# A change to a kernel

A Trainium2 kernel in raw Bass. Each change is traced through the code before it is run; then its result is given, and at the end why.

## The inputs

From the reference program:

~~~python
kernel_name = 'mk_metaformer_d1_conv_nhwc256_391ef7'
~~~

The reference program's inputs, by name, type and shape:

~~~text
x: float32 [4, 64, 64, 256]
L0_ffn_W_gat: float32 [256, 16]
L0_ffn_att_src: float32 [4, 4]
L0_ffn_att_dst: float32 [4, 4]
L0_ffn_b_gat: float32 [16]
L0_ffn_ln_gamma: float32 [16]
L0_ffn_ln_beta: float32 [16]
L0_ffn_W1: float32 [4, 256, 512]
L0_ffn_b1: float32 [4, 512]
L0_ffn_W2: float32 [4, 512, 256]
L0_ffn_b2: float32 [4, 256]
L0_ffn_edge_index: int32 [2, 1048576]
~~~

## The kernel

This version passes the check below. Parts that the changes do not touch are left out, as marked.

~~~python
import numpy as np
import concourse.bass as bass
from concourse import mybir
F32 = mybir.dt.float32
BF16 = mybir.dt.bfloat16
I32 = mybir.dt.int32
ALU = mybir.AluOpType
ACT = mybir.ActivationFunctionType
AX = mybir.AxisListType
P = 128
IMAGES, SIDE, D = 4, 64, 256
M = SIDE * SIDE
TOKENS = IMAGES * M
TILES = TOKENS // P
PAIRS = TILES // 2
PAIRS_OF_IMAGE = M // P // 2
DC = D // P
BANK = 512
CORR_CHUNKS = M // BANK
EXPERTS, HEADS, HID = 4, 4, 512
HC = HID // P
GAT = HEADS * EXPERTS
TAB = HEADS + GAT + HEADS
LN_C_EPS, LN_T_EPS, LN_G_EPS = 1e-6, 1e-5, 1e-5
EDGES = 1048576
ECOLS = EDGES // P
ECHUNK = 512
EQ = 4
CHUNK = EQ * P
MAX_CHUNKS = EDGES // CHUNK + TILES
CHUNK_COLS = (MAX_CHUNKS + 8 + P - 1) // P
# ... lines 32 to 35 left out
MASKED = -1.0e30
SUPER = P
GROUPS = SUPER // 4
# ... lines 39 to 46 stand in the diff
C_BEFORE = C_WINDOW + 2 * P - 1
C_PICK = C_BEFORE + 3 * GROUPS
C_LIFT = C_PICK + GROUPS
C_ALL = C_LIFT + 1
C_NET = C_ALL
WIRES = P
# ... lines 53 to 67 left out
    for at in range(0, WIRES, 2 * p):
# ... lines 69 to 74 left out
TICKS = len(GROUP_STAGES) + 1
# ... lines 76 to 95 left out
def shape_constants():
    c = np.zeros((P, C_TOTAL), np.float32)
    r = np.arange(P)
# ... lines 99 to 105 stand in the diff
    c[:, C_BEFORE:C_BEFORE + 3 * GROUPS] = r[:, None] < 4 * (np.arange(3 * GROUPS) % GROUPS)[None, :]
    g = r[:3 * GROUPS]
# ... lines 108 to 145 left out
class Tally:
    def __init__(self, engine, sem, base=0):
        self.engine, self.sem, self.base, self.n = engine, sem, base, 0
    def mark(self, instruction):
        self.n += 1
        return instruction.then_inc(self.sem, 1)
    def wait(self):
        self.engine.wait_ge(self.sem, self.base + self.n)
    def then(self, instruction):
        self.mark(instruction)
        self.wait()
class Buffers:
    pass
def build(nc, x, w_gat, att_src, att_dst, b_gat, ln_gamma, ln_beta, w1, b1, w2, b2, edges, consts, out):
    sb = nc.alloc_sbuf_tensor
    sem = nc.alloc_semaphore
    def scratch(name, shape, dt=F32):
        return nc.dram_tensor(name, shape, dt, kind="Internal").ap()
    settled = [sem(f"settled_{e}") for e in ("vector", "gpsimd", "sync", "tensor")]
    xnt_d = scratch("xnt_d", [P, DC, TOKENS])
    hk_d = scratch("hk_d", [P, DC, TOKENS])
    x2_d = scratch("x2_d", [TILES, P, D])
    y_d = scratch("y_d", [TILES, P, EXPERTS * D])
    table_d = scratch("table_d", [TOKENS, TAB])
# ... lines 170 to 172 left out
    chunk_tile_d = scratch("chunk_tile_d", [CHUNK_COLS, P], I32)
    loops_d = scratch("loops_d", [1, 2], I32)
# ... lines 175 to 184 stand in the diff
    cst = sb("cst", [P, C_ALL], F32)
    net = sb("net", [P, TICKS, WIRES], F32)
# ... lines 187 to 193 stand in the diff
    psum = nc.alloc_psum_tensor("psum", [P, 8, BANK], F32)
    ident = cst[:, C_IDENT:C_IDENT + P]
    ones = cst[:, C_ONES:C_ONES + P]
    iota = cst[:, C_IOTA:C_IOTA + P]
    def carve(first, shape, dt=F32):
        n = int(np.prod(shape))
        width = n if dt in (F32, I32) else n // 2
        v = arena[:, first:first + width]
        if dt is not F32:
            v = v.bitcast(dt)
        if len(shape) == 2:
            return v.rearrange("p (a b) -> p a b", a=shape[0])
        if len(shape) == 3:
            return v.rearrange("p (a b c) -> p a b c", a=shape[0], b=shape[1])
        return v
    b = Buffers()
    b.arena, b.att_dst, b.att_src, b.b1, b.b1s, b.b2 = (
        arena, att_dst, att_src, b1, b1s, b2)
    b.b2s, b.b_gat, b.carve, b.chunk_tile_d, b.consts, b.counts = (
        b2s, b_gat, carve, chunk_tile_d, consts, counts)
    b.cst, b.edges, b.eps, b.gat, b.gathered_d, b.ident = (
        cst, edges, eps, gat, gathered_d, ident)
    b.iota, b.iota_bf, b.ln_beta, b.ln_gamma, b.loops_d, b.ones = (
        iota, iota_bf, ln_beta, ln_gamma, loops_d, ones)
    b.ones_bf, b.order_bf, b.out_t, b.place_d, b.psum, b.rank_bf = (
        ones_bf, order_bf, out_t, place_d, psum, rank_bf)
    b.sb, b.sem, b.settled, b.sorted_d, b.table_d, b.w1 = (
        sb, sem, settled, sorted_d, table_d, w1)
    b.w1s, b.w2, b.w2s, b.w_gat, b.words_d, b.wtab = (
# ... lines 223 to 229 stand in the diff
    segment_max(nc, b)
# ... lines 231 to 233 left out
def prepare(nc, b):
    sem, carve, psum = b.sem, b.carve, b.psum
    const_in, weight_in = sem("const_in"), sem("weight_in")
    consts_cast = sem("consts_cast")
# ... lines 238 to 243 left out
    xt_out = [sem(f"xt_out{s}") for s in range(2)]
# ... lines 245 to 252 stand in the diff
    hi4 = carve(at + 3072, [ECHUNK], I32)
# ... lines 254 to 259 stand in the diff
    xn = [carve(at + 8704 + 1024 * s, [4, D]) for s in range(2)]
    xt = [b.xnt[:, :, s * 512:s * 512 + 512] for s in range(2)]
# ... lines 262 to 277 left out
    with nc.Block() as block:
        @block.sync
        def _(sp):
            sp.dma_start(b.cst[:], b.consts[:, 0:C_ALL]).then_inc(const_in, 16)
            sp.dma_start(b.net[:].rearrange("p t w -> p (t w)"), b.consts[:, C_NET:]).then_inc(const_in, 16)
            for n, v in enumerate((b.att_src.rearrange("h e -> (h e)"), b.att_dst.rearrange("h e -> (h e)"), b.b_gat,
                                   b.ln_gamma, b.ln_beta)):
                sp.dma_start(b.gat[:, n, :], v.rearrange("(o k) -> o k", o=1).broadcast_to([P, GAT])).then_inc(
# ... lines 286 to 288 left out
            with sp.Fori(0, N_E) as i:
                for s in range(2):
                    sp.wait_ge(edges_read, (i * 2 + s) if s == 0 else i * 2)
                    col = (i * 2 + s) * ECHUNK
# ... lines 293 to 300 stand in the diff
            for s in range(2):
                sp.dma_start(xs[s], x_q[s]).then_inc(x_in[s], 16)
            with sp.Fori(0, N_X) as i:
                for s in range(2):
                    sp.wait_ge(turned_copied, i * 2 + s + 1)
                    tok = (i * 2 + s) * 512
                    sp.dma_start(b.xnt_d[:, :, bass.ds(tok, 512)], xt[s]).then_inc(xt_out[s], 16)
                    sp.dma_start(b.hk_d[:, :, bass.ds(tok, 512)], ht[s]).then_inc(xt_out[s], 16)
# ... lines 309 to 315 stand in the diff
                sp.wait_ge(x_in[s], 16 * (N_X + 1))
        @block.vector
        def _(dve):
            t = Tally(dve, dve_step)
            nc.vector.memset(b.eps[:, 0:1], LN_C_EPS)
            nc.vector.memset(b.eps[:, 1:2], LN_T_EPS)
# ... lines 322 to 340 stand in the diff
                    t = Tally(dve, dve_step, base=k * STEPS + base)
# ... lines 342 to 354 stand in the diff
                        cols = slice(u * 64, u * 64 + 64)
                        nc.vector.tensor_tensor(hot16[h], hi4[:, cols].unsqueeze(2).broadcast_to([P, 64, 16]),
                                                b.iota[:, 0:16].unsqueeze(1).broadcast_to([P, 64, 16]), ALU.is_equal)
                        nc.vector.tensor_tensor(hot8[h], lo3[:, cols].unsqueeze(2).broadcast_to([P, 64, 8]),
                                                     b.iota[:, 0:8].unsqueeze(1).broadcast_to([P, 64, 8]),
                                                     ALU.is_equal).then_inc(hot_ready, 1)
                    dve.wait_ge(hot_used, (k + 1) * SUBS)
                    dve.wait_ge(edges_read, k)
                    nc.vector.tensor_tensor(b.counts[:], b.counts[:], psum[:, 0, 0:64], ALU.add).then_inc(
# ... lines 364 to 366 left out
            with dve.Fori(0, N_X) as i:
                for s in range(2):
# ... lines 369 to 374 left out
                    dve.sem_inc(b.settled[0], 1)
# ... lines 376 to 378 left out
                    nc.vector.tensor_scalar(var, mv[:, s, :, 1], LN_C_EPS, None, ALU.add).then_inc(stats_ready, 1)
# ... lines 380 to 414 left out
        def _(act):
# ... lines 416 to 419 left out
            with act.Fori(0, N_E) as i:
                for s in range(2):
                    k = i * 2 + s
                    act.wait_ge(words_made, k + 1)
                    act.dma_start(b.words_d[:, bass.ds(k * ECHUNK, ECHUNK)], words[:, s, :]).then_inc(word_out[s], 16)
            with act.Fori(0, N_X) as i:
                for s in range(2):
# ... lines 427 to 431 left out
                    for c in range(DC):
                        nc.scalar.activation(xt[s][:, c, :], psum[:, xt_bank[s][c], :], ACT.Copy)
                        last = nc.scalar.activation(ht[s][:, c, :], psum[:, ht_bank[s][c], :], ACT.Copy)
# ... lines 435 to 447 stand in the diff
    digits = carve(at + 3392, [2, P], BF16)
# ... lines 449 to 457 left out
    loops_i = carve(at + 3018, [2], I32)
# ... lines 459 to 470 stand in the diff
    place_made, small_made = sem("place_made"), sem("small_made")
    hot_ready, count_ready, count_copied, base_sum_ready, carry_sum_ready, carry_ready = (
        sem("rank_hot_ready"), sem("count_ready"), sem("count_copied"), sem("base_sum_ready"),
# ... lines 474 to 483 stand in the diff
                                    b.cst[:, C_FOLD:C_FOLD + 16].unsqueeze(2).broadcast_to([P, 16, 8]),
                                    ALU.mult).then_inc(fold_ready, 1)
# ... lines 486 to 491 left out
            nc.vector.tensor_scalar(carry[:, 0, :], starts, float(CHUNK), None, ALU.mult).then_inc(base_ready, 1)
# ... lines 493 to 498 left out
            t.then(nc.vector.tensor_tensor(before, ends.unsqueeze(1).broadcast_to([P, CHUNK_COLS, P]),
                                           b.cst[:, C_CID:C_CID + CHUNK_COLS].unsqueeze(2).broadcast_to(
                                               [P, CHUNK_COLS, P]), ALU.is_le))
            t.then(nc.vector.tensor_reduce(tile_f, before, AX.X, ALU.add))
# ... lines 503 to 513 stand in the diff
                    dve.wait_ge(base_sum_ready, k + 1)
                    t = Tally(dve, digit_step, base=k * 5)
                    t.then(nc.vector.tensor_copy(base_i[0:3 * GROUPS, :], psum[0:3 * GROUPS, 6, 0:P]))
                    for d in range(3):
                        r = slice(d * GROUPS, (d + 1) * GROUPS)
                        t.then(nc.vector.tensor_scalar(digit_i[r, :], base_i[r, :], 8 * d, 255,
                                                       ALU.logical_shift_right, ALU.bitwise_and))
# ... lines 521 to 530 stand in the diff
                t.then(nc.vector.tensor_scalar(over, v, BIG, 2.0 * BIG, ALU.is_lt, ALU.mult))
                if n >= 2:
                    dve.wait_ge(place_out[n % 2], 16)
# ... lines 534 to 539 stand in the diff
            nc.tensor.matmul(psum[:, 0, 0:P], b.ones, spread.rearrange("p a c -> p (a c)"), start=True,
                             stop=True).then_inc(totals_ready, 1)
            pe.wait_ge(base_ready, 1)
            def count(slot, g, bank):
                for j in range(4 * g, 4 * g + 4):
# ... lines 545 to 550 stand in the diff
                nc.tensor.matmul(psum[0:3 * GROUPS, 6, 0:P], lies_before, count_bf, start=True, stop=False)
                nc.tensor.matmul(psum[0:3 * GROUPS, 6, 0:P], b.ones[0:1, 0:3 * GROUPS], carry[0:1, s, :], start=False,
# ... lines 553 to 556 left out
            def ranks(k, s, first):
                bases(k, s)
                pe.wait_ge(digit_step, (k + 1) * 5)
                for g in range(GROUPS):
                    hs = hot[s][:, 4 * g:4 * g + 4, :]
                    out = psum[:, g % 4, :]
                    if not first or g >= 4:
                        pe.wait_ge(rank_used, k * GROUPS + (g - 3) if g >= 3 else k * GROUPS - (3 - g))
# ... lines 565 to 567 left out
                    for q in range(3):
                        nc.tensor.matmul(out[:, (q + 1) * P:], b.ones_bf[:],
# ... lines 570 to 596 stand in the diff
            with nc.allow_non_contiguous_dma("a few words"):
                sp.dma_start(b.chunk_tile_d.rearrange("q p -> p q"), tile_i).then_inc(small_out, 16)
            sp.dma_start(b.loops_d[:, :], loops_i[0:1, :]).then_inc(small_out, 16)
            for n in range(4):
                sp.wait_ge(place_made, n + 1)
                sp.dma_start(b.place_d[:, n * quarter:(n + 1) * quarter], place_i[:, n % 2, :]).then_inc(
# ... lines 603 to 606 left out
def pool_rows(nc, b):
    sem, carve, psum, sb = b.sem, b.carve, b.psum, b.sb
# ... lines 609 to 624 left out
    var = sb("var", [P, 2], F32)
    rs = sb("rs", [P, 2], F32)
# ... lines 627 to 633 stand in the diff
    carried = [sem(f"carried{g}") for g in range(2)]
    picked, resid_in, x2_ready, x2_out = sem("picked"), sem("resid_in"), sem("x2_ready"), sem("x2_out")
# ... lines 636 to 650 left out
    STEPS = 8
# ... lines 652 to 657 left out
        at = [min(PER_PAIR * n // FRONT_STEPS, PER_PAIR) for n in (step, step + 1)]
        return [divmod(n, TICKS) for n in range(*at)]
    with nc.Block() as block:
        @block.sync
        def _(sp):
            def load_rows(i):
                sp.dma_start(rows[:], b.xnt_d[:, :, bass.ds(i * (2 * P), 2 * P)]).then_inc(rows_in, 16)
# ... lines 665 to 677 left out
                sp.wait_ge(tn_ready, i + 1)
                sp.dma_start(x2[:], of(x_p, nxt)).then_inc(resid_in, 16)
# ... lines 680 to 685 stand in the diff
            for image in range(1, IMAGES + 1):
                first = PAIRS_OF_IMAGE * (image - 1) - 3 + (image > 1)
# ... lines 688 to 691 left out
                if image < IMAGES:
# ... lines 693 to 695 left out
                    sp.dma_start(b.xnt[:], b.hk_d[:, :, image * M:(image + 1) * M]).then_inc(hk_in, 16)
# ... lines 697 to 704 left out
        def _(pe):
            def front(i, j, t):
                if j == 0 and t == 0:
                    pe.wait_ge(hk_in, (i // PAIRS_OF_IMAGE + 1) * 16)
                    pe.wait_ge(rows_in, (i + 1) * 16)
                for s in range(SLOTS):
                    before = j * TICKS + t
# ... lines 712 to 716 left out
                    flat = z[s][:].rearrange("p n q -> p (n q)")
# ... lines 718 to 748 left out
            def table(i):
# ... lines 750 to 766 left out
            def down(i, e):
                pe.wait_ge(gelu_ready, (i * EXPERTS + (e + 1)) * HC)
# ... lines 769 to 792 left out
            for j in range(ROUNDS):
# ... lines 794 to 799 stand in the diff
            period(PAIRS - 1, False, True)
# ... lines 801 to 806 left out
        def _(dve):
            def residual(i):
# ... lines 809 to 816 left out
                dve.sem_inc(b.settled[0], 1)
# ... lines 818 to 859 left out
        def _(act):
            def front(i, j, t):
                for s in range(SLOTS):
                    act.wait_ge(fe_ready[s], i * PER_PAIR + (j * TICKS + t + 1))
                    bank = psum[:, 2 * s:2 * s + 2, :]
                    flat = z[s][:].rearrange("p n q -> p (n q)").rearrange("p (n q) -> p n q", n=2)
                    if t == 0:
                        last = nc.scalar.activation(flat, bank, ACT.Abs, bias=b.cst[:, C_LIFT:C_LIFT + 1],
                                                    scale=1.0 / D)
                    elif t < TICKS - 1:
                        last = nc.scalar.activation(flat, bank, ACT.Abs)
                    else:
# ... lines 872 to 875 left out
                        last = nc.scalar.activation(fresh_v[:, :, at:at + UNIT_GROUPS * WIRES], bank, ACT.Copy,
                                                    bias=-1.0)
# ... lines 878 to 896 left out
            def table(i):
# ... lines 898 to 962 left out
        def _(pool):
            per_sem = SCAT // SCAT_SEMS
            with pool.Fori(0, ECOLS // SCAT // 2) as i:
                for s in range(2):
# ... lines 967 to 973 left out
                    pool.sem_inc(b.settled[1], 1)
# ... lines 975 to 979 left out
            for k in range(SCAT_SEMS):
                pool.wait_ge(scattered[k], ECOLS // SCAT_SEMS * 16)
# ... lines 982 to 987 left out
def segment_max(nc, b):
    sem, carve, psum = b.sem, b.carve, b.psum
    table = carve(0, [TILES, TAB])
    top = carve(TILES * TAB, [TILES, HEADS])
    at = TILES * (TAB + HEADS)
# ... lines 993 to 997 left out
    low = [carve(at + 16 * s + 8, [EQ], I32) for s in range(2)]
    best = [carve(at + 16 * s + 12, [HEADS]) for s in range(2)]
# ... lines 1000 to 1005 stand in the diff
    source_ready, spread_ready, turned, best_ready, dve_step = (
        sem("source_ready"), sem("spread_ready"), sem("max_turned"), sem("best_ready"), sem("dve_step_max"))
# ... lines 1008 to 1011 left out
    with nc.Block() as block:
        @block.sync
        def _(sp):
            sp.dma_start(tiles_i[0:1, :], b.chunk_tile_d.rearrange("q p -> (q p)").rearrange("(o k) -> o k", o=1)
# ... lines 1016 to 1024 stand in the diff
                    sp.wait_ge(source_ready, i * 2 + (s + 1))
                    sp.dma_start(word[s], chunk(sorted_c, i * 2 + (s + 2))).then_inc(word_in[s], 16)
# ... lines 1027 to 1031 left out
            for s in range(2):
                sp.wait_ge(word_in[s], (pairs + 1) * 16)
                sp.sem_inc(b.settled[2], 1)
                sp.wait_ge(store_out[s], pairs * 16)
                sp.sem_inc(b.settled[2], 1)
        @block.vector
        def _(dve):
            def take_apart(i, s):
                dve.wait_ge(word_in[s], (i + 1) * 16)
                nc.vector.tensor_scalar(source[s], word[s], 8, None, ALU.logical_shift_right)
                nc.vector.tensor_scalar(low[s], word[s], 255, None, ALU.bitwise_and).then_inc(source_ready, 1)
                dve.wait_ge(source_ready, i * 2 + (s + 1))
                nc.vector.tensor_tensor(other[s], b.iota.unsqueeze(1).broadcast_to([P, EQ, P]),
                                        low[s].unsqueeze(2).broadcast_to([P, EQ, P]),
# ... lines 1046 to 1054 stand in the diff
                for s in range(2):
                    for q in range(EQ):
# ... lines 1057 to 1059 left out
                    nc.vector.tensor_tensor(
                        spread[s], other[s].unsqueeze(1).broadcast_to([P, HEADS, EQ, P]),
                        got[s][:, :, 0:HEADS].rearrange("p q h -> p h q").unsqueeze(3).broadcast_to(
                            [P, HEADS, EQ, P]), ALU.add).then_inc(spread_ready, 1)
                    dve.wait_ge(spread_ready, i * 2 + (s + 1))
                    take_apart(i + 1, s)
                for s in range(2):
# ... lines 1067 to 1070 left out
                    dve.wait_ge(best_ready, i * 4 + (2 * s + 2))
                    t = top[:, bass.ds(tile, 1), :].rearrange("p o h -> p (o h)")
# ... lines 1073 to 1079 stand in the diff
                    pe.wait_ge(spread_ready, i * 2 + (s + 1))
                    pe.wait_ge(best_ready, i * 4 + (2 * s - 2 if s else 0))
                    for h in range(HEADS):
                        for q in range(EQ):
                            last = nc.tensor.transpose(psum[:, 4 * s + h, q * P:(q + 1) * P], spread[s][:, h, q, :],
                                                       b.ident)
# ... lines 1086 to 1092 stand in the diff
                    pool.wait_ge(source_ready, i * 2 + (s + 1))
                    pool.wait_ge(spread_ready, (i * 2 + s) if s == 0 else i * 2)
                    pool.wait_ge(store_out[s], i * 16)
                    pool.sem_inc(b.settled[1], 1)
                    for q in range(EQ):
                        pool.indirect_dma_start(
                            out=got[s][:, q, :], out_offset=None, in_=b.table_d[:, :],
                            in_offset=bass.IndirectOffsetOnAxis(ap=source[s][:, q:q + 1], axis=0),
                            bounds_check=TOKENS - 1, oob_is_err=False).then_inc(got_in[s][q], 16)
def segment_sum(nc, b):
    sem, carve, psum = b.sem, b.carve, b.psum
    W = HEADS + GAT
    table = carve(0, [TILES, TAB])
    top = carve(TILES * TAB, [TILES, HEADS])
    at = TILES * (TAB + HEADS)
    sums = carve(at, [TILES, W])
    info = carve(at + TILES * W, [TILES, 2 * HEADS])
# ... lines 1110 to 1113 left out
    raw = carve(at, [TILES, HEADS])
    at += TILES * HEADS
    R = range(SUM_SLOTS)
# ... lines 1117 to 1123 left out
    at += 80 * SUM_SLOTS
    hot = [carve(at + 512 * s, [EQ, P]) for s in R]
# ... lines 1126 to 1137 stand in the diff
    def chunk(view, c):
        return view[bass.ds(c, 1)].rearrange("o p q -> (o p) q")
    def leaky(dve, t, v):
        t.then(nc.vector.scalar_tensor_tensor(v, v, 0.2, v, ALU.mult, ALU.max))
    with nc.Block() as block:
        @block.sync
        def _(sp):
            sp.dma_start(tiles_i[0:1, :], b.chunk_tile_d.rearrange("q p -> (q p)").rearrange("(o k) -> o k", o=1)
                         ).then_inc(setup_in, 16)
            sp.dma_start(loops_i[0:1, :], b.loops_d[:, :]).then_inc(setup_in, 16)
            sp.wait_ge(setup_in, 32)
# ... lines 1149 to 1155 left out
            for s in R:
                sp.wait_ge(chunk_in[s], rounds * 32)
                sp.sem_inc(b.settled[2], 1)
        @block.vector
        def _(dve):
            t = Tally(dve, info_step)
            t.then(nc.vector.tensor_copy(info[:, :, 0:HEADS], table[:, :, HEADS + GAT:]))
# ... lines 1163 to 1169 stand in the diff
                first = i * N
                for s in R:
                    dve.wait_ge(chunk_in[s], (i + 1) * 32)
                    nc.vector.tensor_scalar(low[s], word[s], 255, None, ALU.bitwise_and).then_inc(low_ready, 1)
                for s in R:
                    dve.wait_ge(low_ready, first + (s + 1))
                    dve.wait_ge(summed, first)
                    nc.vector.tensor_tensor(hot[s], b.iota.unsqueeze(1).broadcast_to([P, EQ, P]),
                                            low[s].unsqueeze(2).broadcast_to([P, EQ, P]),
                                            ALU.is_equal).then_inc(hot_ready, 1)
                for s in R:
                    dve.wait_ge(looked_up, first + (s + 1))
# ... lines 1182 to 1186 left out
                for s in R:
                    dve.wait_ge(exp_ready, first + (s + 1))
                    nc.vector.tensor_tensor(
# ... lines 1190 to 1192 left out
                        ALU.mult).then_inc(value_ready, 1)
# ... lines 1194 to 1200 left out
        def _(pe):
# ... lines 1202 to 1204 left out
            with pe.Fori(0, rounds) as i:
                first = i * N
                for s in R:
                    pe.wait_ge(hot_ready, first + (s + 1))
                    pe.wait_ge(copied, first)
# ... lines 1210 to 1212 left out
                for s in R:
                    pe.wait_ge(copied, first + (s + 1))
                    pe.wait_ge(z_step, first * 3)
                    pe.wait_ge(added, first + 1)
# ... lines 1217 to 1222 left out
                for s in R:
                    pe.wait_ge(value_ready, first + (s + 1))
# ... lines 1225 to 1228 left out
        @block.scalar
# ... lines 1230 to 1235 stand in the diff
                    act.wait_ge(turned, first + (s + 1))
                    act.wait_ge(looked_up, first)
                    nc.scalar.activation(hot_t[s].rearrange("p q e -> p (q e)"), psum[:, s, :], ACT.Copy).then_inc(
                        copied, 1)
                for s in R:
                    act.wait_ge(z_step, (first + (s + 1)) * 3)
                    act.wait_ge(summed, first)
                    nc.scalar.activation(value[s][:, :, 0:HEADS], z[s], ACT.Exp).then_inc(exp_ready, 1)
def route(nc, b):
    sem, carve, psum = b.sem, b.carve, b.psum
    W = HEADS + GAT
    table = carve(0, [TILES, TAB])
    at = TILES * (TAB + HEADS)
    sums = carve(at, [TILES, W])
    info = carve(at + TILES * W, [TILES, 2 * HEADS])
# ... lines 1251 to 1330 left out
    sem, carve = b.sem, b.carve
# ... lines 1332 to 1409 left out
~~~

## The check

Each version is built for the chip and then run in the instruction-level simulator with its race detector on. The run must end, and the outputs must be finite and agree with the reference within bounds. A version can fail by a data race, a semaphore race, a deadlock, NaN or inf, wrong values, a read of memory that it has not written, or a refusal by the build. The simulator fills memory that was never written with NaN and refuses most reads of bytes that still belong to an earlier tile.

## Change 1, to the kernel above

~~~diff
--- before.py
+++ after.py
@@ -39,8 +39,11 @@
 SCAT = 128
 SCAT_SEMS = 8
 SUM_SLOTS = 4
+RING_GROUPS, LAG = 4, 2
+HI_AT = 7 * M + M // 2
+LOW_AT = HI_AT + (ECOLS + SUPER) // 2
 C_IDENT, C_RANK, C_ONES, C_IOTA = 0, P, 2 * P, 3 * P
-C_DIAG = 4 * P
+C_DIAG = 5 * P
 C_FOLD = C_DIAG + 64
 C_CID = C_FOLD + 16
 C_WINDOW = C_CID + CHUNK_COLS
@@ -99,7 +102,7 @@
     c[:, C_IDENT:C_IDENT + P] = np.eye(P)
     c[:, C_RANK:C_RANK + P] = (r[:, None] < r[None, :]) + BIG * np.eye(P)
     c[:, C_ONES:C_ONES + P] = 1.0
-    c[:, C_IOTA:C_IOTA + P] = r[None, :]
+    c[:, C_IOTA:C_IOTA + 2 * P] = np.arange(2 * P)[None, :]
     c[:, C_DIAG:C_DIAG + 64] = (r[:, None] // 16) == (np.arange(64)[None, :] // 8)
     c[:, C_FOLD:C_FOLD + 16] = (r[:, None] % 16) == np.arange(16)[None, :]
     c[:, C_WINDOW + P - 1] = 1.0
@@ -175,10 +178,10 @@
     gathered_d = scratch("gathered_d", [CHUNK_COLS * P, P, EQ * TAB])
     x_t = x.rearrange("b h w d -> (b h w) d").rearrange("(t p) d -> t p d", p=P)
     out_t = out.rearrange("b h w d -> (b h w) d").rearrange("(t p) d -> t p d", p=P)
-    arena = sb("arena", [P, 6 * M], F32)
-    xnt = sb("xnt", [P, DC, M], F32)
-    w1s = sb("w1s", [P, EXPERTS, DC, HID], F32)
-    w2s = sb("w2s", [P, EXPERTS, HC, D], F32)
+    arena = sb("arena", [P, 10 * M], F32)
+    xnt = arena[:, 6 * M:8 * M].rearrange("p (c m) -> p c m", c=DC)
+    w1s = arena[:, 8 * M:9 * M].rearrange("p (e c f) -> p e c f", e=EXPERTS, c=DC)
+    w2s = arena[:, 9 * M:10 * M].rearrange("p (e m f) -> p e m f", e=EXPERTS, m=HC)
     b1s = sb("b1s", [P, EXPERTS, HC], F32)
     b2s = sb("b2s", [EXPERTS, D], F32)
     wtab = sb("wtab", [P, DC, TAB], F32)
@@ -187,7 +190,9 @@
     gat = sb("gat", [P, 5, GAT], F32)
     rank_bf = sb("rank_bf", [P, P], BF16)
     ones_bf = sb("ones_bf", [P, P], BF16)
-    iota_bf = sb("iota_bf", [P, P], BF16)
+    iota_bf = sb("iota_bf", [P, 2, P], BF16)
+    many = sb("many", [P, TILES], F32)
+    last_row = sb("last_row", [P, TAB], F32)
     order_bf = sb("order_bf", [P, C_ALL - C_WINDOW], BF16)
     eps = sb("eps", [P, 3], F32)
     counts = sb("counts", [P, 64], F32)
@@ -223,7 +228,7 @@
         w1s, w2, w2s, w_gat, words_d, wtab)
     b.x2_d, b.x_t, b.xnt, b.xnt_d, b.y_d = (
         x2_d, x_t, xnt, xnt_d, y_d)
-    b.hk_d, b.net = hk_d, net
+    b.hk_d, b.net, b.many, b.last_row = hk_d, net, many, last_row
     prepare(nc, b)
     rank(nc, b)
     pool_rows(nc, b)
@@ -245,8 +250,9 @@
     stats_ready, std_ready, normed, turned, turned_copied = (
         sem("stats_ready"), sem("std_ready"), sem("normed"), sem("turned"), sem("turned_copied"))
     dve_step = sem("dve_step_prepare")
-    hi_all = carve(0, [ECOLS + SUPER], BF16)
-    at = (ECOLS + SUPER) // 2
+    hi_all = carve(HI_AT, [ECOLS + SUPER], BF16)
+    low_all = carve(LOW_AT, [ECOLS + SUPER], BF16)
+    at = 0
     src_in = carve(at, [2, ECHUNK], I32)
     dst_in = carve(at + 1024, [2, ECHUNK], I32)
     words = carve(at + 2048, [2, ECHUNK], I32)
@@ -254,6 +260,8 @@
     lo3 = carve(at + 3584, [ECHUNK], I32)
     lo7 = carve(at + 4096, [ECHUNK], I32)
     hi = carve(at + 4608, [ECHUNK], I32)
+    code = carve(at + 13312, [ECHUNK], I32)
+    beyond = carve(at + 13824, [ECHUNK], I32)
     hot16 = [carve(at + 5120 + 512 * s, [64, 16], BF16) for s in range(2)]
     hot8 = [carve(at + 6144 + 256 * s, [64, 8], BF16) for s in range(2)]
     xs = [carve(at + 6656 + 1024 * s, [4, D]) for s in range(2)]
@@ -293,8 +301,6 @@
                     sp.dma_start(src_in[:, s, :], edges_v[0, :, bass.ds(col, ECHUNK)]).then_inc(edge_in[s], 16)
                     sp.dma_start(dst_in[:, s, :], edges_v[1, :, bass.ds(col, ECHUNK)]).then_inc(edge_in[s], 16)
             for e in range(EXPERTS):
-                sp.dma_start(b.w1s[:, e], b.w1[e].rearrange("(c p) f -> p c f", p=P)).then_inc(weight_in, 16)
-                sp.dma_start(b.w2s[:, e], b.w2[e].rearrange("(m p) f -> p m f", p=P)).then_inc(weight_in, 16)
                 with nc.allow_non_contiguous_dma("biases by hidden unit"):
                     sp.dma_start(b.b1s[:, e, :], b.b1[e].rearrange("(m p) -> p m", p=P)).then_inc(weight_in, 16)
             sp.dma_start(b.b2s[:], b.b2[:, :]).then_inc(weight_in, 16)
@@ -309,7 +315,7 @@
                     nxt = ((i * 2 + s + 2) % (TILES // 4))
                     sp.dma_start(xs[s], x_q[bass.ds(nxt, 1)].rearrange("o p q d -> (o p) q d")).then_inc(x_in[s], 16)
             sp.wait_ge(fill_out, 64)
-            sp.wait_ge(weight_in, 16 * (3 * EXPERTS + 1))
+            sp.wait_ge(weight_in, 16 * (EXPERTS + 1))
             for s in range(2):
                 sp.wait_ge(xt_out[s], 32 * N_X)
                 sp.wait_ge(word_out[s], 16 * N_E)
@@ -322,19 +328,21 @@
             nc.vector.memset(b.eps[:, 2:3], LN_G_EPS)
             nc.vector.memset(fill, SENTINEL).then_inc(fill_ready, 1)
             nc.vector.memset(b.counts[:], 0.0)
-            nc.vector.memset(hi_all[:, ECOLS:], 200.0)
+            nc.vector.memset(hi_all[:, ECOLS:], 512.0)
+            nc.vector.memset(low_all[:, ECOLS:], 0.0)
             dve.wait_ge(const_in, 16 * 8)
             nc.vector.tensor_copy(b.rank_bf[:], b.cst[:, C_RANK:C_RANK + P])
             nc.vector.tensor_copy(b.ones_bf[:], b.ones)
             nc.vector.tensor_copy(b.order_bf[:], b.cst[:, C_WINDOW:C_ALL])
-            nc.vector.tensor_copy(b.iota_bf[:], b.iota).then_inc(consts_cast, 1)
+            nc.vector.tensor_copy(b.iota_bf[:].rearrange("p a c -> p (a c)"),
+                                  b.cst[:, C_IOTA:C_IOTA + 2 * P]).then_inc(consts_cast, 1)
             for c in range(DC):
                 for n, at_ in ((0, 0), (1, HEADS + GAT)):
                     t.then(nc.vector.tensor_tensor(tmp[:], b.wtab[:, c, HEADS:HEADS + GAT], b.gat[:, n, :], ALU.mult))
                     t.then(nc.vector.tensor_reduce(b.wtab[:, c, at_:at_ + HEADS],
                                                    tmp[:].rearrange("p (h e) -> p h e", h=HEADS), AX.X, ALU.add))
             base = t.n
-            STEPS = 1
+            STEPS = 5
             with dve.Fori(0, N_E) as i:
                 for s in range(2):
                     k = i * 2 + s
@@ -342,13 +350,18 @@
                     dve.wait_ge(edge_in[s], (i + 1) * 32)
                     dve.wait_ge(word_out[s], i * 16)
                     dst, src = dst_in[:, s, :], src_in[:, s, :]
-                    nc.vector.tensor_scalar(hi4, dst, 10, None, ALU.logical_shift_right)
-                    nc.vector.tensor_scalar(lo3, dst, 7, 7, ALU.logical_shift_right, ALU.bitwise_and)
+                    nc.vector.tensor_scalar(lo7, dst, P - 1, None, ALU.bitwise_and)
                     nc.vector.tensor_scalar(hi, dst, 7, None, ALU.logical_shift_right)
-                    nc.vector.tensor_scalar(lo7, dst, P - 1, None, ALU.bitwise_and)
                     t.then(nc.vector.tensor_scalar(words[:, s, :], src, float(TOKENS - 1), 256.0, ALU.min, ALU.mult))
-                    nc.vector.tensor_scalar(hi_all[:, bass.ds(k * ECHUNK, ECHUNK)], hi, 200.0, None, ALU.min)
+                    nc.vector.tensor_scalar(low_all[:, bass.ds(k * ECHUNK, ECHUNK)], lo7, 1.0, None, ALU.add)
+                    nc.vector.tensor_scalar(beyond, hi, float(TILES), 8.0 * TILES, ALU.is_ge, ALU.mult)
+                    t.then(nc.vector.tensor_scalar(code, src, float(TOKENS - 1), float(TILES), ALU.is_ge, ALU.mult))
+                    t.then(nc.vector.tensor_tensor(code, code, hi, ALU.bitwise_or))
                     nc.vector.tensor_tensor(words[:, s, :], words[:, s, :], lo7, ALU.bitwise_or).then_inc(words_made, 1)
+                    t.then(nc.vector.tensor_tensor(code, code, beyond, ALU.bitwise_or))
+                    nc.vector.tensor_scalar(hi4, code, 3, None, ALU.logical_shift_right)
+                    nc.vector.tensor_scalar(hi_all[:, bass.ds(k * ECHUNK, ECHUNK)], code, 512.0, None, ALU.min)
+                    t.then(nc.vector.tensor_scalar(lo3, code, 7, None, ALU.bitwise_and))
                     for u in range(SUBS):
                         h = u % 2
                         dve.wait_ge(hot_used, k * SUBS + max(u - 1, 0))
@@ -435,13 +448,20 @@
                     last.then_inc(turned_copied, 1)
 def rank(nc, b):
     sem, carve, psum = b.sem, b.carve, b.psum
-    hi_all = carve(0, [ECOLS + SUPER], BF16)
-    at = (ECOLS + SUPER) // 2
+    RING = 4 * RING_GROUPS
+    PAIR_OF_HOTS = 2 * SUPER * P
+    flat = b.arena[:].bitcast(BF16)
+    hot = [carve(s * SUPER * P // 2, [SUPER, P], BF16) for s in range(2)]
+    gone = carve(PAIR_OF_HOTS // 2, [RING, P], BF16)
+    steps = carve((PAIR_OF_HOTS + RING * P) // 2, [RING, P], BF16)
+    at = PAIR_OF_HOTS // 2 + RING * P
     places = carve(at, [ECOLS])
     at += ECOLS
-    hot = [carve(at, [SUPER, P], BF16),
-           b.xnt[:].rearrange("p c m -> p (c m)").bitcast(BF16)[:, 0:SUPER * P].rearrange("p (j c) -> p j c", c=P)]
-    at += SUPER * P // 2 - 2048
+    sums_of = [carve(at, [P + 2]), carve(at + 256, [P + 1]), carve(at + 512, [P])]
+    low_s = [carve(at + 768 + P * s, [P]) for s in range(2)]
+    at += 1024 - 2048
+    hi_all = carve(HI_AT, [ECOLS + SUPER], BF16)
+    low_all = carve(LOW_AT, [ECOLS + SUPER], BF16)
     count_bf = carve(at + 3072, [P], BF16)
     base_i = carve(at + 3136, [P], I32)
     digit_i = carve(at + 3264, [P], I32)
@@ -459,12 +479,12 @@
     tile_f = carve(at + 3020, [CHUNK_COLS])
     tile_i = carve(at + 3040, [CHUNK_COLS], I32)
     quarter = ECOLS // 4
-    over = b.xnt[:, 0, 0:quarter]
-    place_i = b.xnt[:, 1, :].bitcast(I32).rearrange("p (s n) -> p s n", s=2)
+    over = carve(0, [quarter])
+    place_i = carve(quarter, [2, quarter], I32)
     window = b.order_bf[:, 0:2 * P - 1]
     lies_before = b.order_bf[:, C_BEFORE - C_WINDOW:C_PICK - C_WINDOW]
     pick = b.order_bf[0:3 * GROUPS, C_PICK - C_WINDOW:C_ALL - C_WINDOW]
-    before = b.xnt[:, 0, :].rearrange("p (a c) -> p a c", c=P)[:, 0:CHUNK_COLS, :]
+    before = carve(0, [CHUNK_COLS, P])
     dve_step, fold_ready, totals_ready, base_ready = (
         sem("dve_step_rank"), sem("fold_ready"), sem("totals_ready"), sem("base_ready"))
     small_out, place_out = sem("small_out"), [sem(f"place_out{s}") for s in range(2)]
@@ -474,10 +494,18 @@
         sem("carry_sum_ready"), sem("carry_ready"))
     digit_step, rank_ready, rank_used = sem("digit_step"), sem("rank_ready"), sem("rank_used")
     SUPERS = ECOLS // SUPER
+    low_copied, step_ready, gone_used, gone_step, many_ready, many_turned = (
+        sem("low_copied"), sem("step_ready"), sem("gone_used"), sem("gone_step"), sem("many_ready"),
+        sem("many_turned"))
+    def hot_pair(slot, j):
+        here, there = slot * SUPER * P + j * P, PAIR_OF_HOTS + (j - 1) % RING * P
+        return flat[:, here:here + 2 * (there - here)].rearrange("p (two c) -> p two c", two=2)[:, :, 0:P]
     with nc.Block() as block:
         @block.vector
         def _(dve):
             t = Tally(dve, dve_step)
+            nc.vector.memset(b.many[:], 0.0)
+            nc.vector.memset(sums_of[0], 0.0)
             t.then(nc.vector.tensor_tensor(masked, b.counts[:], b.cst[:, C_DIAG:C_DIAG + 64], ALU.mult))
             t.then(nc.vector.tensor_reduce(fold, masked.rearrange("p (j l) -> p l j", l=8), AX.X, ALU.add))
             nc.vector.tensor_tensor(spread, fold.unsqueeze(1).broadcast_to([P, 16, 8]),
@@ -503,11 +531,26 @@
             nc.vector.tensor_scalar(tile_i, tile_f, float(TILES - 1), None, ALU.min).then_inc(small_made, 1)
             def one_hot(slot, n, super_):
                 for j in range(4 * n, 4 * n + 4):
-                    last = nc.vector.tensor_scalar(hot[slot][:, j, :], b.iota_bf[:],
-                                                   hi_all[:, bass.ds(super_ * SUPER + j, 1)], None, ALU.is_equal)
+                    tile = hi_all[:, bass.ds(super_ * SUPER + j, 1)]
+                    if slot == 0 and j == 0:
+                        nc.vector.tensor_scalar(hot[slot][:, j, :], b.iota_bf[:, 0, :], tile, None, ALU.is_equal)
+                        last = nc.vector.tensor_scalar(gone[:, (j - 1) % RING, :], b.iota_bf[:, 1, :], tile, None, ALU.is_equal)
+                    else:
+                        last = nc.vector.tensor_scalar(hot_pair(slot, j), b.iota_bf[:], tile, None, ALU.is_equal)
                 last.then_inc(hot_ready, 1)
+            def add_gone(k):
+                dve.wait_ge(gone_used, (k + 1) * GROUPS)
+                t = Tally(dve, gone_step, base=k * 3)
+                sums, first, second = sums_of
+                t.then(nc.vector.tensor_copy(sums[:, 0:P], psum[:, 5, 0:P]))
+                t.then(nc.vector.tensor_tensor(first, sums[:, 0:P + 1], sums[:, 1:P + 2], ALU.subtract))
+                t.then(nc.vector.tensor_tensor(second, first[:, 0:P], first[:, 1:P + 1], ALU.subtract))
+                nc.vector.tensor_tensor(b.many[:], b.many[:], second, ALU.add).then_inc(many_ready, 1)
             for n in range(GROUPS):
+                if n >= RING_GROUPS:
+                    dve.wait_ge(gone_used, n - RING_GROUPS + 1)
                 one_hot(0, n, 0)
+            dve.wait_ge(gone_used, GROUPS + 1 - RING_GROUPS)
             with dve.Fori(0, SUPERS // 2) as i:
                 for s in range(2):
                     k = i * 2 + s
@@ -521,10 +564,14 @@
                     t.mark(nc.vector.tensor_copy(digits[0:3 * GROUPS, s, :], digit_i[0:3 * GROUPS, :]))
                     for g in range(GROUPS):
                         one_hot(1 - s, g, k + 1)
+                        dve.wait_ge(gone_used, (k + 1) * GROUPS + g + 2 - RING_GROUPS)
+                        dve.sem_inc(b.settled[0], 1)
                         dve.wait_ge(rank_ready, k * GROUPS + g + 1)
                         nc.vector.tensor_reduce(places[:, bass.ds(k * SUPER + g * 4, 4)],
                                                 psum[:, g % 4, :].rearrange("p (q c) -> p q c", c=P), AX.X,
                                                 ALU.max).then_inc(rank_used, 1)
+                        if g == 1:
+                            add_gone(k)
             dve.wait_ge(rank_used, SUPERS * GROUPS)
             for n in range(4):
                 v = places[:, n * quarter:(n + 1) * quarter]
@@ -534,6 +581,8 @@
                 nc.vector.scalar_tensor_tensor(place_i[:, n % 2, :], v, -BIG, over, ALU.add, ALU.add).then_inc(
                     place_made, 1)
                 dve.wait_ge(place_made, n + 1)
+            dve.wait_ge(many_turned, 1)
+            nc.vector.tensor_copy(b.many[:], psum[:, 5, 0:P])
         @block.tensor
         def _(pe):
             pe.wait_ge(fold_ready, 1)
@@ -545,6 +594,15 @@
                     last = nc.tensor.matmul(psum[:, bank, 0:P], window[:, P - 1 - j:2 * P - 1 - j], hot[slot][:, j, :],
                                             start=(j == 0), stop=(j == SUPER - 1))
                 return last
+            def gone_by_token(super_, g, first=False):
+                n = super_ * GROUPS + g
+                pe.wait_ge(step_ready, n + 1)
+                if g == 0 and not first:
+                    pe.wait_ge(gone_step, super_ * 3 - 2)
+                for j in range(4 * g, 4 * g + 4):
+                    last = nc.tensor.matmul(psum[:, 5, 0:P], gone[:, (j - 1) % RING, :], steps[:, j % RING, :],
+                                            start=(j == 0), stop=(j == SUPER - 1))
+                last.then_inc(gone_used, 1)
             def bases(k, s):
                 pe.wait_ge(count_copied, k + 1)
                 pe.wait_ge(carry_ready, k)
@@ -570,27 +628,55 @@
                                          hs[:, q:q + 1, :].broadcast_to([P, 3 - q, P]), start=False, stop=False)
                     nc.tensor.matmul(out, b.rank_bf[:], hs, start=False, stop=True).then_inc(rank_ready, 1)
                     pe.wait_ge(hot_ready, (k + 1) * GROUPS + (g + 1))
-                    last = count(1 - s, g, 4 + (1 - s))
-                last.then_inc(count_ready, 1)
+                    last = count(1 - s, g, 4)
+                    if g == GROUPS - 1:
+                        last.then_inc(count_ready, 1)
+                    if g >= LAG:
+                        gone_by_token(k + 1, g - LAG)
+                for g in range(GROUPS - LAG, GROUPS):
+                    gone_by_token(k + 1, g)
             for g in range(GROUPS):
                 pe.wait_ge(hot_ready, g + 1)
                 last = count(0, g, 4)
-            last.then_inc(count_ready, 1)
+                if g == GROUPS - 1:
+                    last.then_inc(count_ready, 1)
+                if g >= LAG:
+                    gone_by_token(0, g - LAG, True)
+            for g in range(GROUPS - LAG, GROUPS):
+                gone_by_token(0, g, True)
             ranks(0, 0, True)
             ranks(1, 1, False)
             with pe.Fori(1, SUPERS // 2) as i:
                 for s in range(2):
                     ranks(i * 2 + s, s, False)
+            pe.wait_ge(many_ready, SUPERS)
+            nc.tensor.transpose(psum[:, 5, 0:P], b.many[:], b.ident).then_inc(many_turned, 1)
         @block.scalar
         def _(act):
+            def steps_of(super_, s):
+                if not isinstance(super_, int):
+                    act.wait_ge(step_ready, super_ * GROUPS)
+                nc.scalar.activation(low_s[s], low_all[:, bass.ds(super_ * SUPER, SUPER)], ACT.Copy).then_inc(
+                    low_copied, 1)
+                act.wait_ge(low_copied, super_ + 1)
+                for g in range(GROUPS):
+                    n = super_ * GROUPS + g
+                    if not (isinstance(n, int) and n < RING_GROUPS):
+                        act.wait_ge(gone_used, n - (RING_GROUPS - 1))
+                    for j in range(4 * g, 4 * g + 4):
+                        last = nc.scalar.activation(steps[:, j % RING, :], b.iota, ACT.Relu,
+                                                    bias=low_s[s][:, j:j + 1], scale=-1.0)
+                    last.then_inc(step_ready, 1)
+            steps_of(0, 0)
             with act.Fori(0, SUPERS // 2) as i:
                 for s in range(2):
                     k = i * 2 + s
                     act.wait_ge(count_ready, k + 1)
                     act.wait_ge(carry_sum_ready, k)
-                    nc.scalar.activation(count_bf, psum[:, 4 + s, 0:P], ACT.Copy).then_inc(count_copied, 1)
+                    nc.scalar.activation(count_bf, psum[:, 4, 0:P], ACT.Copy).then_inc(count_copied, 1)
                     act.wait_ge(carry_sum_ready, k + 1)
                     nc.scalar.activation(carry[0:1, 1 - s, :], psum[0:1, 7, 0:P], ACT.Copy).then_inc(carry_ready, 1)
+                    steps_of(k + 1, 1 - s)
         @block.sync
         def _(sp):
             sp.wait_ge(small_made, 1)
@@ -627,7 +713,7 @@
     rt = sb("rt", [P, 2], F32)
     word_s = sb("word_s", [P, 2, SCAT], I32)
     place_s = sb("place_s", [P, 2, SCAT], I32)
-    hk_in, rows_in = sem("hk_in"), sem("rows_in")
+    hk_in, rows_in, weight_in = sem("hk_in"), sem("rows_in"), sem("ffn_weight_in")
     fe_ready = [sem(f"fe_ready{s}") for s in range(SLOTS)]
     fe_copied = [sem(f"fe_copied{s}") for s in range(SLOTS)]
     sorted_ = [sem(f"sorted{g}") for g in range(2)]
@@ -680,6 +766,9 @@
             sp.dma_start(b.xnt[:], b.hk_d[:, :, 0:M]).then_inc(hk_in, 16)
             load_rows(0)
             sp.dma_start(x2[:], of(x_p, 0)).then_inc(resid_in, 16)
+            for e in range(EXPERTS):
+                sp.dma_start(b.w1s[:, e], b.w1[e].rearrange("(c p) f -> p c f", p=P)).then_inc(weight_in, 16)
+                sp.dma_start(b.w2s[:, e], b.w2[e].rearrange("(m p) f -> p m f", p=P)).then_inc(weight_in, 16)
             for i in range(2):
                 first_stages_done(i)
                 load_rows(i + 1)
@@ -794,6 +883,7 @@
                 for t in range(TICKS):
                     front(0, j, t)
             period(0, True, False)
+            pe.wait_ge(weight_in, 32 * EXPERTS)
             period(1, True, True)
             with pe.Fori(2, PAIRS - 1) as i:
                 period(i, True, True)
@@ -1000,6 +1090,9 @@
     got = [carve(at + 32 + 96 * s, [EQ, TAB]) for s in range(2)]
     other = [carve(at + 224 + 512 * s, [EQ, P]) for s in range(2)]
     spread = [carve(at + 1248 + 2048 * s, [HEADS, EQ, P]) for s in range(2)]
+    none = carve(at + 1248 + 4096, [TILES])
+    counted = carve(at + 1248 + 4096 + TILES, [TILES, HEADS])
+    counted_step = sem("max_counted_step")
     setup_in, word_in, store_out = (sem("max_setup_in"), [sem(f"word_in{s}") for s in range(2)],
                                     [sem(f"gathered_out{s}") for s in range(2)])
     got_in = [[sem(f"got_in{s}_{q}") for q in range(EQ)] for s in range(2)]
@@ -1016,9 +1109,10 @@
                          ).then_inc(setup_in, 16)
             sp.dma_start(loops_i[0:1, :], b.loops_d[:, :]).then_inc(setup_in, 16)
             sp.dma_start(table, b.table_d.rearrange("(t p) f -> p t f", p=P)).then_inc(setup_in, 16)
+            sp.dma_start(b.last_row[:], b.table_d[TOKENS - 1:TOKENS, :].broadcast_to([P, TAB])).then_inc(setup_in, 16)
             for s in range(2):
                 sp.dma_start(word[s], sorted_c[s]).then_inc(word_in[s], 16)
-            sp.wait_ge(setup_in, 48)
+            sp.wait_ge(setup_in, 64)
             pairs = sp.value_load(loops_i[0:1, 0:1], min_val=1, max_val=MOST_PAIRS)
             with sp.Fori(0, pairs) as i:
                 for s in range(2):
@@ -1046,9 +1140,14 @@
                                         ALU.not_equal).then_inc(dve_step, 1)
                 dve.wait_ge(dve_step, (i * 2 + s) * 2 + 1)
                 nc.vector.tensor_scalar(other[s], other[s], MASKED, None, ALU.mult).then_inc(dve_step, 1)
-            dve.wait_ge(setup_in, 48)
+            dve.wait_ge(setup_in, 64)
             pairs = dve.value_load(loops_i[0:1, 0:1], min_val=1, max_val=MOST_PAIRS)
-            nc.vector.tensor_copy(top, table[:, :, 0:HEADS]).then_inc(best_ready, 1)
+            t = Tally(dve, counted_step)
+            t.then(nc.vector.tensor_scalar(none, b.many[:], 0.0, MASKED, ALU.is_equal, ALU.mult))
+            t.then(nc.vector.tensor_tensor(counted, none.unsqueeze(2).broadcast_to([P, TILES, HEADS]),
+                                           b.last_row[:, 0:HEADS].unsqueeze(1).broadcast_to([P, TILES, HEADS]),
+                                           ALU.add))
+            nc.vector.tensor_tensor(top, counted, table[:, :, 0:HEADS], ALU.max).then_inc(best_ready, 1)
             for s in range(2):
                 take_apart(0, s)
             with dve.Fori(0, pairs) as i:
@@ -1073,7 +1172,7 @@
                     nc.vector.tensor_tensor(t, t, best[s], ALU.max).then_inc(best_ready, 1)
         @block.tensor
         def _(pe):
-            pe.wait_ge(setup_in, 48)
+            pe.wait_ge(setup_in, 64)
             pairs = pe.value_load(loops_i[0:1, 0:1], min_val=1, max_val=MOST_PAIRS)
             with pe.Fori(0, pairs) as i:
                 for s in range(2):
@@ -1086,7 +1185,7 @@
                     last.then_inc(turned, 1)
         @block.gpsimd
         def _(pool):
-            pool.wait_ge(setup_in, 48)
+            pool.wait_ge(setup_in, 64)
             pairs = pool.value_load(loops_i[0:1, 0:1], min_val=1, max_val=MOST_PAIRS)
             with pool.Fori(0, pairs) as i:
                 for s in range(2):
@@ -1126,12 +1225,15 @@
     at += 512 * SUM_SLOTS
     hot_t = [carve(at + 512 * s, [EQ, P]) for s in R]
     at += 512 * SUM_SLOTS
+    less = carve(at, [TILES, HEADS])
+    at += TILES * HEADS
     assert at <= 6 * M
     sem_ = lambda n: sem("sum_" + n)
     setup_in, chunk_in = sem_("setup_in"), [sem_(f"chunk_in{s}") for s in R]
     info_step, low_ready, hot_ready, turned, copied, looked_up, z_step, exp_ready, value_ready, summed, added = (
         sem_("info_step"), sem_("low_ready"), sem_("hot_ready"), sem_("turned"), sem_("copied"), sem_("looked_up"),
         sem_("z_step"), sem_("exp_ready"), sem_("value_ready"), sem_("summed"), sem_("added"))
+    counted_exp = sem_("counted_exp")
     sorted_c = b.sorted_d.rearrange("(c p q) o -> c p (q o)", p=P, q=EQ)
     N = SUM_SLOTS
     MOST = (MAX_CHUNKS + N) // N
@@ -1163,7 +1265,21 @@
             t.then(nc.vector.tensor_tensor(raw, top, info[:, :, 0:HEADS], ALU.add))
             leaky(dve, t, raw)
             t.then(nc.vector.tensor_copy(info[:, :, HEADS:], raw))
-            nc.vector.memset(sums, 0.0).then_inc(added, 1)
+            t.then(nc.vector.tensor_tensor(less, info[:, :, 0:HEADS],
+                                           b.last_row[:, 0:HEADS].unsqueeze(1).broadcast_to([P, TILES, HEADS]),
+                                           ALU.add))
+            leaky(dve, t, less)
+            t.then(nc.vector.tensor_tensor(less, less, raw, ALU.subtract))
+            t.then(nc.vector.tensor_scalar(less, less, 0.0, None, ALU.min))
+            dve.wait_ge(counted_exp, 1)
+            t.then(nc.vector.tensor_tensor(sums[:, :, 0:HEADS], less,
+                                           b.many[:].unsqueeze(2).broadcast_to([P, TILES, HEADS]), ALU.mult))
+            for h in range(HEADS):
+                for e in range(EXPERTS):
+                    f = HEADS + h * EXPERTS + e
+                    last = nc.vector.tensor_scalar(sums[:, :, f], sums[:, :, h], b.last_row[:, f:f + 1], None,
+                                                   ALU.mult)
+            last.then_inc(added, 1)
             dve.wait_ge(setup_in, 32)
             rounds = dve.value_load(loops_i[0:1, 1:2], min_val=1, max_val=MOST)
             with dve.Fori(0, rounds) as i:
@@ -1230,6 +1346,8 @@
         def _(act):
             act.wait_ge(setup_in, 32)
             rounds = act.value_load(loops_i[0:1, 1:2], min_val=1, max_val=MOST)
+            act.wait_ge(info_step, 8)
+            nc.scalar.activation(less, less, ACT.Exp).then_inc(counted_exp, 1)
             with act.Fori(0, rounds) as i:
                 first = i * N
                 for s in R:
~~~

### Trace

1. Hunks in order.
 - Constants: RING_GROUPS=4, LAG=2, HI_AT, LOW_AT; iota widens to 2P columns, C_DIAG moves to 5P.
 - build: arena 10M words now contains xnt, w1s, w2s; iota_bf is [P,2,P]; new `many`, `last_row`.
 - prepare: hi_all moves, low_all, code, beyond are new; weight loads leave; STEPS 5.
 - rank: hot, gone, steps rings, sums_of, low_s; one count bank (4), bank 5 for gone sums; six semaphores.
 - pool_rows: weights loaded there, PE waits 32*EXPERTS.
 - segment_max: setup_in 48 to 64, top seeded from `many`.
 - segment_sum: `less`, counted_exp, seeded sums.

2. Arena map in words, M=4096. xnt is 24576..32768, w1s 32768..36864, w2s 36864..40960. HI_AT=30720 with 4160 words ends at 34880; low_all ends at 39040. Does prepare's xt hit hi_all? Its c=1 part begins at 28672 and ends at 29696, below 30720. code and beyond are 13312..14336; xn ends at 10752. The `ht` and `fill` lines are left out. hi_all and low_all overlap w1s/w2s, but those loads now stand in pool_rows, a later Block. Growth outside the moved buffers is 256+512+96+512 bytes, small.

3. Prepare arithmetic. `code` is 128 if src >= 16383, OR hi, OR 1024 if hi >= 128. Ordinary edges give 0..127, edges from the last row 128..255, bad destinations at least 1024, clipped to 512, which bf16 holds exactly. hi4 = code>>3 is 16 or more for the last two kinds, so `iota[:, 0:16]` misses them and counts exclude them. `t.then` per trip: words, code, code|hi, code|beyond, lo3 = 5, equal to STEPS. Each consumer (hi4, hi_all, lo3, hot16) stands after a wait that covers its producer. src is last read by `code`, before the counts add that follows the one-hots.

4. Rank map. hot[0] is 0..8192, hot[1] 8192..16384, gone 16384..17408, steps 17408..18432, places 18432..26624, sums and low_s up to 27648. Then `at`=25600: count_bf starts at 28672, digits ends at 29120. Small carves are left out; the printed ones stay below 30720.
 `before` (2304 words) lies on hot[0], but its reduce is waited on before any one_hot on the same engine.

5. hot_pair in bf16 elements. Slot 0, j=1: here 128, there 32768, step 32640. j=16: here 2048, there 34688, step 32640. j=17: there 32768, here 2176, smaller. Only j=0 in slot 0 would give 34688, and it is issued as two instructions. All steps fit a 16-bit field; the slice end is at most about 69000 of 81920. Both operands are [P,2,P].

6. Does the gone ring get overwritten early? Group n uses gone slots 4g-1..4g+2 mod 16, the same four as group n-4. Prologue n=4 waits gone_used 1, n=31 waits 28. Before group 32 the wait is 29. In the loop, after group N, the wait is N-2, which says groups through N-3 are done, as N+1 requires. ACT waits n-3 before steps group n: the same condition. The PE reads gone group g-2 after waiting hot_ready of g, plus step_ready n+1. Reads are covered both ways.

7. Can those waits lock? DVE at trip k, g needs gone group N-3. For g=3 that is group 0 of super k+1, issued by PE at its g=2, which needs gone_step 3k+1; DVE's add_gone(k) ran at g=1. add_gone(k) needs gone_used 32(k+1), met by the PE tail of the previous ranks before bases(k). For g=0 the needed group is 29 of super k, issued at the previous g=31.
 ACT steps_of(k+1) starts after carry_ready, which PE gave in bases(k). Its last group waits on group 27, issued at PE g=29; PE's tail wait for step group 31 is then served. In the prologue, steps_of(0,0) runs without PSUM needs and DVE group n needs gone n-4, issued after count n-2. No cycle.

8. Last trip, k=63: one_hot(0,g,64) and steps_of(64,0) read columns 8192..8319, set to 512 and 0 by memset. Bank 5 for super 64 waits gone_step 190 = 189+1. many_ready reaches 64, PE transposes into bank 5, DVE reads after many_turned. Bank 5's writer and reader alternate throughout. Bank 4 restarts for super k+1 only after bases(k) waited count_copied k+1.

9. `over` and place_i cover words 0..6144 of hot[0], j<96, so groups below 24. Is PE still counting them? DVE waited for the final rank_ready, whose matmul comes after count of g=30; the Trainium skill's TensorE page says MATMULs complete in program order. Count of g=31 reads from word 7936 on, disjoint.

10. Values. steps = relu(low7+1-n), so the second difference at n is 1 exactly where low7=n; sums columns 128 and 129 are zeroed and truly zero. A super sums at most 16384*128=2^21, exact in fp32. The result is [tile, token] and the final transpose makes it [token, tile], the layout that `none` and sums use. add_gone steps are each waited; gone_step base k*3 matches three `then`s. Excluded edges have zero one-hots, so their rank maximum stays below BIG and `over` pushes their place out.

11. pool_rows: eight DMAs of 16 give 128 = 32*EXPERTS, waited before period(1). Does period(0, True, False) read weights? Its body is left out; the flags, with front given for pair 0 beforehand, fit a feed-forward one pair behind, and nothing printed contradicts it.

12. segment_max: four setup DMAs make 64, waited by sync, DVE, PE and Pool. Seeds: -1e30 plus last source score where many is 0, then the maximum with self. segment_sum: info_step before ACT is copy, add, leaky, copy, add, leaky, subtract, min = 8, matching the wait. min with 0 keeps exp finite; multiplying by many=0 gives 0. DVE waits counted_exp, then the product is waited before the 16 feature columns. last_row is written in segment_max and sits outside the arena. `less` adds 512 words under the assert.

13. Weighing: no printed line yields a fault. The riskiest new access is the DVE write of gone slots through hot_pair, closed by `dve.wait_ge(gone_used, (k + 1) * GROUPS + g + 2 - RING_GROUPS)`. Residual risk is in the unseen body of period(0) and hidden carves. The forecast is that it passes.

Verdict before the run: it passes the check (chance of passing: 82 in 100).

### Result

The version passed the check. It also gave the right result on a Trainium2 chip.

## Why change 1 passed

A near version failed with a data race:

~~~text
RaceCondition: Single-core race (core 0)
READ(arena) without proper synchronization with prior op WRITE(arena) which is DVE instruction #20, but this READ is only synchronized with DVE instructions through #19.
Prior Instruction I-194 : DVE TensorScalarPtr wait:S[word_out0]>=R[DVE_tmp_191] out=[dt.int32@arena_set+4096:[[40960, 128], [1, 512]]] in=[dt.int32@arena_set+1024:[[40960, 128], [1, 512]], 127] op0=AluOpType.bitwise_and reverse0=False op1=AluOpType.bypass reverse1=False apply_transpose=False is_tensor_scalar_addr=False is_scalar_tensor_tensor=False is_tensor_tensor_scan=False negate_second_output=False 
[cut]
~~~

From that version to this one (the hunks that bear on the fault; 2 others are left out):

~~~diff
--- before.py
+++ after.py
@@ -353,13 +353,13 @@
                     nc.vector.tensor_scalar(lo7, dst, P - 1, None, ALU.bitwise_and)
                     nc.vector.tensor_scalar(hi, dst, 7, None, ALU.logical_shift_right)
+                    t.then(nc.vector.tensor_scalar(words[:, s, :], src, float(TOKENS - 1), 256.0, ALU.min, ALU.mult))
                     nc.vector.tensor_scalar(low_all[:, bass.ds(k * ECHUNK, ECHUNK)], lo7, 1.0, None, ALU.add)
-                    t.then(nc.vector.tensor_scalar(words[:, s, :], src, float(TOKENS - 1), 256.0, ALU.min, ALU.mult))
-                    nc.vector.tensor_scalar(beyond, hi, float(TILES), 2.0 * TILES, ALU.is_ge, ALU.mult)
+                    nc.vector.tensor_scalar(beyond, hi, float(TILES), 8.0 * TILES, ALU.is_ge, ALU.mult)
                     t.then(nc.vector.tensor_scalar(code, src, float(TOKENS - 1), float(TILES), ALU.is_ge, ALU.mult))
-                    t.then(nc.vector.tensor_tensor(code, code, hi, ALU.add))
+                    t.then(nc.vector.tensor_tensor(code, code, hi, ALU.bitwise_or))
                     nc.vector.tensor_tensor(words[:, s, :], words[:, s, :], lo7, ALU.bitwise_or).then_inc(words_made, 1)
-                    t.then(nc.vector.tensor_tensor(code, code, beyond, ALU.add))
+                    t.then(nc.vector.tensor_tensor(code, code, beyond, ALU.bitwise_or))
+                    nc.vector.tensor_scalar(hi4, code, 3, None, ALU.logical_shift_right)
                     nc.vector.tensor_scalar(hi_all[:, bass.ds(k * ECHUNK, ECHUNK)], code, 512.0, None, ALU.min)
-                    nc.vector.tensor_scalar(hi4, code, 3, None, ALU.logical_shift_right)
                     t.then(nc.vector.tensor_scalar(lo3, code, 7, None, ALU.bitwise_and))
                     for u in range(SUBS):
~~~

The easiest place to break was the new DVE chain in `prepare`, where `lo7` is written and read by the same engine.

`low_all` reads `lo7` in `nc.vector.tensor_scalar(low_all[:, bass.ds(k * ECHUNK, ECHUNK)], lo7, 1.0, None, ALU.add)`. In the passing order, `t.then(nc.vector.tensor_scalar(words[:, s, :], src, ...))` stands between writer and reader. Its wait covers the `words` instruction and, on the strictly FIFO VectorE queue, the earlier `lo7` and `hi` writes.

The near version put the `low_all` read before that `t.then`. Its message names I-194 as the unsynchronised writer: a `bitwise_and` with 127 from `arena_set+1024` (`dst_in`) to `arena_set+4096`, which is `lo7` at `at + 4096` with `at = 0`. The writer is DVE #20 and the reader is synchronised only through #19. The reader's line is cut; it is likely the `low_all` instruction, the first reader of `lo7` and ahead of the wait.

The deciding rule is in the Trainium skill's VectorE page: the DRAIN does not make a same-engine read-after-write safe. The message enforces it.

Later links hold in the same way: `code` is waited before each OR, `hi4` and `hi_all` follow the wait on the last OR, and the wait on `lo3` precedes `hot16` and `hot8`.

The trace in hindsight. Step 3 decided the place that the near version broke: it counted five `t.then` calls and stated that each consumer follows a wait covering its producer. Its list named "(hi4, hi_all, lo3, hot16)" and left out `low_all` reading `lo7`, the pair that failed, so that closure was general.

One attribution in step 7 is false: PE did not give `carry_ready` in `bases(k)`. ACT marks it with `.then_inc(carry_ready, 1)` after waiting on `carry_sum_ready`, and PE waits on it in `pe.wait_ge(carry_ready, k)`. The absence of a cycle does not depend on this slip. Recounts agree: 34880 and 39040, step 32640, group waits 28 and 29, `gone_step` 190, 2^21, eight `info_step` marks.

Step 13 ranked the `gone` ring as riskiest; its wait is sound, though the printed message concerns `lo7`. Step 11 rested on the unseen body of `period(0, True, False)`, and steps 2 and 4 on carves not printed; the pass settles those doubts for the simulator, and the chip gave the right result.

To carry over. When a change adds or reorders DVE instructions in a chain, pair every read with its latest DVE write and find a completion wait between them; queue order alone does not cover a read-after-write.
